# A change to a kernel

A Trainium2 kernel in Tile. Each change is traced through the code before it is run; then its result is given, and at the end why.

## The inputs

From the reference program:

~~~python
kernel_name = 'mk_gnn_resnorm_d2_gnn_r8_1fa59f'
~~~

The reference program's inputs, by name, type and shape:

~~~text
x: float32 [6250, 128]
src: int32 [100000]
dst: int32 [100000]
edge_attr_128: float32 [100000, 128]
edge_weight: float32 [100000]
L0_gnn_W1: float32 [128, 128]
L0_gnn_b1: float32 [128]
L0_gnn_W2: float32 [128, 128]
L0_gnn_b2: float32 [128]
L1_gnn_fc_w: float32 [128, 128]
L1_gnn_fc_r_w: float32 [128, 128]
L1_gnn_attn_w: float32 [1, 384]
L1_gnn_loop_w: float32 [128, 128]
~~~

## The kernel

This version passes the check below. Parts that the changes do not touch are left out, as marked.

~~~python
from contextlib import ExitStack
import concourse.bass as bass
import concourse.tile as tile
from concourse import mybir
from concourse.bass import ds
from concourse.masks import make_identity
from concourse._compat import with_exitstack
F32 = mybir.dt.float32
BF16 = mybir.dt.bfloat16
I32 = mybir.dt.int32
AF = mybir.ActivationFunctionType
OP = mybir.AluOpType
AX = mybir.AxisListType
DVE = mybir.EngineType.DVE
PSUM = bass.MemoryType.PSUM
DRAM = bass.MemoryType.DRAM
P = 128
# ... lines 18 to 21 left out
TC = 16
CC = P * TC
NL = CC // P
WC = 144
# ... lines 26 to 30 left out
TE = 4
# ... lines 32 to 34 left out
def gnn_kernel(ctx, tc, x, src, dst, ea, ew, W1, b1, W2, b2, fcw, fcrw, attn, loopw, out):
    nc = tc.nc
    N, D = x.shape
    E = src.shape[0]
    assert D == P
    NB = -(-N // P)
    NP = max(N + WC, NB * P)
# ... lines 42 to 47 left out
    CF, crem = divmod(E, CC)
    assert crem % TC == 0 and CC <= 2 * crem
    NC = CF + 1
    assert 9 <= NC <= 64
    batches, c0 = [], 0
# ... lines 53 to 56 left out
    NT = len(batches)
    GP = N // P // 4
    BP = 4 * GP
    HB = BP // 2
    G = GP + GS
    F = 5
    GE, NBE = G + G % 2, NB + NB % 2
    NF = GE * F + GS
# ... lines 65 to 74 left out
    const = ctx.enter_context(tc.tile_pool(name="const", bufs=1))
# ... lines 76 to 79 left out
    dram = ctx.enter_context(tc.tile_pool(name="dram", bufs=1, space=DRAM))
    keep = ctx.enter_context(tc.tile_pool(name="keep", bufs=1))
# ... lines 82 to 84 left out
    zd = dram.tile([N, D], F32, name="zd")
# ... lines 86 to 99 left out
    WJ = WC + J
    iota_i = ed.tile([P, WJ], I32, name="iota_i")
    nc.gpsimd.iota(iota_i, pattern=[[1, WJ]], base=0, channel_multiplier=0)
    iota = const.tile([P, WJ], F32, name="iota")
# ... lines 104 to 118 left out
    nc.gpsimd.iota(iotap_i, pattern=[[0, 2]], base=0, channel_multiplier=1)
# ... lines 120 to 130 left out
    before = const.tile([P, P], F32, name="before")
    behind = const.tile([P, P], F32, name="behind")
# ... lines 133 to 148 left out
    wfrT = const.tile([P, D], F32, name="wfrT")
# ... lines 150 to 162 left out
    place = keep.tile([P, NL // 8, NC], F32, name="place")
# ... lines 164 to 166 left out
    blks = keep.tile([P, NC, NL], BF16, name="blks")
    dots = keep.tile([P, NC, TC], F32, name="dots")
    asr = keep.tile([P, NC * NL + 2], F32, name="asr")
    same = keep.tile([P, NT, P + 1], BF16, name="same")
# ... lines 171 to 176 left out
    def load_rows(eng, to, of, spread=True):
# ... lines 178 to 188 left out
    def store_blocks(eng, table, of, b0, n):
        b1_ = min(b0 + n, NB)
        full = min(b1_, NB - 1)
# ... lines 192 to 195 left out
    def load_blocks(to, of):
        full = (NB - 1) * P
# ... lines 198 to 205 left out
    def twice(of):
        return of[..., None].to_broadcast([*of.shape, 2])
    def equal_to(out, of, n, row=iotab):
        row = row[:, :n].rearrange("p (h d) -> p h d", d=2)
        some = [P, of.shape[1], n // 2, 2]
# ... lines 211 to 213 left out
        some = [P, TC, k, GE // 2, 2]
# ... lines 215 to 217 left out
    def parts(to, of, eng, copy=nc.vector.tensor_copy):
# ... lines 219 to 226 left out
    def load_some(eng, to, of, b0, n):
        full = min(b0 + n, NB - 1)
# ... lines 229 to 232 left out
    def transpose_blocks(pool, to, of, first=0, count=NB):
# ... lines 234 to 254 left out
        ps = ps_pool.tile([NB, P], F32, name="mm")
# ... lines 256 to 262 left out
        at = slice(b0 * P, b0 * P + row.shape[-1])
# ... lines 264 to 269 left out
        at = slice(b0 * P, min((b0 + n) * P, N))
        nc.vector.tensor_scalar(acc[:, at], acc[:, at], cols[:, 0:1], 0.0, op0=OP.add, op1=OP.max)
    def scaled(acc, pool):
        rows = [by_dinv(acc, b0, 4, pool) for b0 in range(0, NB, 4)]
# ... lines 274 to 282 left out
    def dinv_row(b0, n, pool, bufs=2):
# ... lines 284 to 286 left out
        nc.sync.dma_start(row[:, :w], flat[None, b0 * P : b0 * P + w].to_broadcast([P, w]))
        return row[:, :w]
    def table_of(inT, w, table, hot, acc, pool, wp, beside=None):
        nc.vector.memset(acc[:, N:], 0.0)
        dinv_rows = {}
        def row_ahead(b0):
            if b0 < NB:
                dinv_rows[b0] = dinv_row(b0, 4, wp, 4 if hot is not None else 2)
        for k in range(0, 12 if hot is not None else 4, 4):
            row_ahead(k)
        for b0 in range(0, NB, 4):
            some = blocks[b0 : b0 + 4]
            n = sum(nb for _, nb in some)
            at = slice(b0 * P, b0 * P + n)
            row = dinv_rows.pop(b0)
            row_ahead(b0 + (12 if hot is not None else 4))
# ... lines 303 to 307 left out
            st = wp.tile([P, 4, D], F32, name="rows", bufs=3)
            if beside:
                for b, nb in some:
                    nc.scalar.activation(st[:nb, b - b0, :], ps[:nb, b - b0, :], AF.Copy, scale=dinv[:nb, b : b + 1])
            else:
                for p, k in whole(some, b0):
                    of = slice(b0 + k.start, b0 + k.stop)
                    nc.vector.tensor_tensor(st[:p, k, :], ps[:p, k, :],
                                            dinv[:p, of, None].to_broadcast([p, k.stop - k.start, D]), op=OP.mult)
            store_blocks(nc.sync, table, st, b0, 4)
            if hot is not None and b0 < BP:
                split_parts(hot[:, b0 : b0 + 4], st, wp)
            nc.vector.tensor_mul(acc[:, at], psT[:, :n], row)
            if beside:
                beside()
# ... lines 323 to 341 left out
    def whole(some, b0):
        n = sum(nb == P for _, nb in some)
        return [(P, slice(0, n))] * (n > 0) + [(some[-1][1], slice(n, n + 1))] * (n < len(some))
    def x1_of(acc, b0, n, xp, pool, to_hot):
        some = blocks[b0 : b0 + n]
        w = sum(nb for _, nb in some)
        at = slice(b0 * P, b0 * P + w)
        xt = xp.tile([P, 4, D], F32, name="xt")
        load_some(nc.sync, xt, x, b0, n)
        scale = by_dinv(acc, b0, n, xp)
        next(scale)
        yield
        next(scale, None)
        nc.scalar.activation(acc[:, at], acc[:, at], AF.Sigmoid, bias=cols[:, 1:2])
        yield
        ps = pool.tile([P, 4, D], F32, name="mm")
# ... lines 358 to 362 left out
        yield from normed(xt, some, b0, xp)
        store_blocks(nc.sync, x1d, xt, b0, n)
        yield
        x1T = xp.tile([P, 512], F32, name="x1T")
        ps = pool.tile([P, 512], F32, name="mm")
        for b, nb in some:
            nc.tensor.transpose(ps[:, (b - b0) * P : (b - b0) * P + nb], xt[:nb, b - b0, :], ident[:nb, :nb])
        nc.scalar.copy(x1T[:, :w], ps[:, :w])
        yield
        st = xp.tile([P, 4, D], F32, name="zrows")
        for k0 in range(0, len(some), 2):
# ... lines 374 to 376 left out
                k = b - b0 - k0
                nc.tensor.matmul(ps[:nb, k, :], x1T[:, (b - b0) * P : (b - b0) * P + nb], wfT, start=True, stop=True)
            for p, k in whole(two, b0 + k0):
                to = slice(k0 + k.start, k0 + k.stop)
                nc.scalar.copy(st[:p, to, :], ps[:p, k, :D])
                nc.vector.tensor_copy(asd[:p, b0 + to.start : b0 + to.stop, :], ps[:p, k, D:])
        store_blocks(nc.sync, zd, st, b0, n)
        yield
        ps = pool.tile([P, 512], F32, name="mm")
        nc.tensor.matmul(ps[:, :w], wfl, x1T[:, :w], start=True, stop=True)
        nc.scalar.copy(acc[:, at], ps[:, :w])
        if to_hot and b0 < BP:
            m = min(n, BP - b0)
            part = xp.tile([P, 4, 3, D], BF16, name="part", bufs=1)
            nc.scalar.copy(part[:, :m, 0, :], st[:, :m])
            yield
            left = xp.tile([P, 4, D], F32, name="low")[:, :m]
            nc.vector.tensor_sub(left, st[:, :m], part[:, :m, 0, :])
            nc.vector.tensor_copy(part[:, :m, 1, :], left)
            nc.vector.tensor_sub(part[:, :m, 2, :], left, part[:, :m, 1, :])
# ... lines 397 to 403 stand in the diff
        for b, nb in some:
            of = slice(b * P, b * P + nb)
            if sum_r is not None:
                nc.tensor.matmul(agg[:nb, b - b0, :], sum_r[:, of], wfrT, start=True, stop=False)
            nc.tensor.matmul(agg[:nb, b - b0, :], sum_x[:, of], ident, start=sum_r is None, stop=True)
        for p, k in whole(some, b0):
            nc.vector.scalar_tensor_tensor(fin[:p, k, :], agg[:p, k, :], 0.0, fin[:p, k, :], op0=OP.max, op1=OP.add)
        yield
        yield from normed(fin, some, b0, xp)
        store_blocks(nc.sync, out, fin, b0, n)
    class Pieces:
        def __init__(self, start):
            self.ahead = [(min((b0 + n) * P, N), start(b0, n)) for b0, n in groups]
            self.at = None
            next(self.ahead[0][1])
        def go(self, low, steps):
            while steps > 0:
                if self.at is None:
                    if not self.ahead or self.ahead[0][0] > low:
                        return
                    self.at = self.ahead.pop(0)[1]
                    if self.ahead:
                        next(self.ahead[0][1])
                if next(self.at, self) is self:
                    self.at = None
                steps -= 1
        def finish(self):
            left = [self.at] * (self.at is not None) + [piece for _, piece in self.ahead]
            self.at, self.ahead = None, []
            while left:
                left = [piece for piece in left if next(piece, self) is not self]
    def pick(c, mask, hot, ps_g, wp, gots=4):
        rows = []
        for g0 in range(0, GP, 4):
            n = min(4, GP - g0)
            ps = ps_g.tile([P, 4, D], F32, name="g")
            for g in range(n):
                for k in range(3):
                    for q in range(4):
                        picked = nc.tensor.matmul(ps[32 * q : 32 * q + 32, g, :],
                                         mask[:, (g0 + g) * P + 32 * q : (g0 + g) * P + 32 * q + 32],
                                         hot[:, 4 * (g0 + g) + q, k, :], start=k == 0, stop=k == 2)
            got = wp.tile([P, 4, D], F32, name="got", bufs=gots)
            for g in range(n):
                nc.scalar.activation(got[:, g, :], ps[:, g, :], AF.Copy, scale=swt[:, c, g0 + g : g0 + g + 1])
            rows += [got[:, g, :] for g in range(n)]
            if g0 + 8 <= GP:
                most = picked
        return rows, most, picked
    def bring(c, table, wp, fars, behind=None):
        rows = []
        for g in range(GS):
            got = wp.tile([P, D], F32, name="far", bufs=fars)
            brought = nc.gpsimd.indirect_dma_start(
                out=got, out_offset=None, in_=table[:, :],
                in_offset=bass.IndirectOffsetOnAxis(ap=sidx[:, c, g : g + 1], axis=0))
            if behind is not None:
                tc.add_manual_dep(brought.ins, behind.ins.name,
                                  mybir.DependencyInfo(mybir.DependencyClass.Sync, mybir.DependencyReason.DATA),
                                  reason="rows by DMA beside the sums behind it")
            rows.append(got)
        return rows
    def sum_masks(c, wp, halved=True, nears=2):
        NEAR = GP * WC
        wm = wp.tile([P, NEAR + FARS], F32, name="wm")
        fb = wp.tile([P, FARS], BF16, name="fb", bufs=nears)
        if halved:
            wb = wp.tile([P, NEAR], BF16, name="wb", bufs=nears)
            equal_to(wb.rearrange("p (g w) -> p g w", w=WC), sdst[:, c, :GP], WC, iota1)
            half = GP // 2 * WC
            for n0 in (0, half):
                nc.scalar.copy(wm[:, n0 : n0 + half], wb[:, n0 : n0 + half])
        else:
            nc.vector.tensor_tensor(wm[:, :NEAR].rearrange("p (g w) -> p g w", w=WC),
                                    iota[:, None, 1 : WC + 1].to_broadcast([P, GP, WC]),
                                    sdst[:, c, :GP, 0:1].to_broadcast([P, GP, WC]), op=OP.is_equal)
        masks_ = [(0, wm[:, g * WC : g * WC + WC]) for g in range(GP)]
        if c < CF:
            some = [P, GS, FW // 2, 2]
            nc.vector.tensor_tensor(fb.rearrange("p (g h d) -> p g h d", g=GS, d=2),
                                    fiota.rearrange("p g (h d) -> p g h d", d=2),
                                    sdst[:, c, GP:, None, :].to_broadcast(some), op=OP.is_equal)
        at = 0
        for g, (n0, w) in enumerate(far_parts[c]):
            m, b = wm[:, NEAR + at : NEAR + at + w], fb[:, at : at + w]
            if c >= CF:
                nc.vector.tensor_tensor(b, iota[:, 1 + n0 : 1 + n0 + w],
                                        sdst[:, c, GP + g, 0:1].to_broadcast([P, w]), op=OP.is_equal)
            nc.scalar.activation(m, b, AF.Copy, scale=swt[:, c, GP + g : GP + g + 1])
            masks_.append((n0, m))
            at += w
        return masks_
    def scatter(held, ps_w):
        rows, wm = held
        ps = ps_w.tile([P, WC], F32, name="win")
        for g, (row, (n0, m)) in enumerate(zip(rows, wm)):
            done = nc.tensor.matmul(ps[:, n0 : n0 + m.shape[-1]], row, m, start=g == 0, stop=g == len(rows) - 1)
            if g == 0:
                begun = done
        return ps, begun
    def add_in(acc, c, sums):
        ps, _ = sums
        at = cbase_of(c)
        nc.vector.tensor_add(acc[:, ds(at, WC)], acc[:, ds(at, WC)], ps)
# ... lines 508 to 513 left out
    with tc.tile_pool(name="prep", bufs=1) as prep, tc.tile_pool(name="ps_p", bufs=3, space=PSUM) as ps_mm, \
            tc.tile_pool(name="ps_s", bufs=2, space=PSUM) as ps_sm:
        dst_i = prep.tile([NC, CC], I32, name="dst_i")
# ... lines 517 to 527 left out
        for to, of in ((w1, W1), (w2, W2), (wf, fcw), (wfr, fcrw), (wl, loopw)):
# ... lines 529 to 619 left out
        ps = ps_mm.tile([P, 4, D], F32, name="mm")
# ... lines 621 to 630 left out
    hot_pool = hotp.enter_context(tc.tile_pool(name="hot", bufs=1))
    deg3 = hot_pool.tile([P, NP], F32, name="deg3", tag="hot")[0:3, :]
    acc1 = accp1.tile([P, NP], F32, name="acc1", tag="A")
    BATCH = 7
    sorts, c0 = [], 0
# ... lines 636 to 641 left out
    sp = sorting.enter_context(tc.tile_pool(name="sort", bufs=2))
# ... lines 643 to 654 left out
    def plan_batch(at, c0, n):
        cs = range(c0, c0 + n)
        some = slice(c0, c0 + n)
        of = {}
# ... lines 659 to 674 left out
        def add_up(c):
            oh, a2, a4, a8 = of.pop(("count", c))
            ps = ps_r.tile([P, 2, 512], F32, name="r")
            for h in range(2):
                ks = slice(h * HB, h * HB + HB)
                full = ps[:, h, : HB * TC].rearrange("p (k t) -> p k t", t=TC)
# ... lines 681 to 722 left out
            of["slots"] = sp.tile([P, BATCH, NF], F32, name="slots")
# ... lines 724 to 726 left out
        def spread_edges(c):
            rec2 = of.pop(("rec2", c))
            ohm = sp.tile([P, TC, P], BF16, name="ohm")
# ... lines 730 to 732 left out
            put = sp.tile([P, TC, NF + NF % 2], BF16, name="put")
# ... lines 734 to 737 left out
        def gather_slots(c):
            ohm, put = of.pop(("put", c))
# ... lines 740 to 743 left out
        def keep_slots():
            slots = of["slots"]
            field = slots[:, :n, : GE * F].rearrange("p c (f g) -> p c f g", f=F)[:, :, :, :G]
            of["sr"] = sr = sp.tile([P, BATCH * GP], BF16, name="sr")
# ... lines 748 to 755 left out
            nc.tensor.matmul(ps[: n * GP, :], of.pop("sr")[:, : n * GP], identb, start=True, stop=True)
# ... lines 757 to 778 left out
    at = 0
    for c0, n in sorts:
        at = plan_batch(at, c0, n)
    done = [0]
# ... lines 783 to 799 left out
    with tc.tile_pool(name="xs0", bufs=1) as xp, tc.tile_pool(name="ps_d", bufs=2, space=PSUM) as ps_mm, \
            tc.tile_pool(name="ps_dw", bufs=2, space=PSUM) as ps_w, tc.tile_pool(name="ps_dd", bufs=1, space=PSUM) as ps_dd:
# ... lines 802 to 809 left out
        with tc.high_priority():
            for c0 in range(0, NC, 7):
                n = min(7, NC - c0)
                ms = xp.tile([P, 7, WJ], BF16, name="dm", bufs=2)
# ... lines 814 to 817 left out
                    ps = ps_w.tile([3, WC], F32, name="win")
# ... lines 819 to 833 left out
    hot = hot_pool.tile([P, BP, 3, D], BF16, name="hot", tag="hot")
    with tc.tile_pool(name="tab1", bufs=1) as xp, tc.tile_pool(name="ps_t1", bufs=5, space=PSUM) as ps_mm:
        table_of(acc1, w1, g1, hot, acc1, ps_mm, xp, lambda: sort_to(min(done[0] + 1, len(plan))))
    TL = TC - TE
    def dots_of(et, c0, n, ts):
        some = [(P, c0, min(n, CF - c0))] * (c0 < CF) + [(crem // TC, CF, 1)] * (c0 + n > CF)
        for p, c, m in some:
            part = et[:p, c - c0 : c - c0 + m]
# ... lines 842 to 851 left out
    def early_dots(pool):
        ets, late = {}, slice(TL, TC)
        def load(c):
            if c < NC:
                ets[c] = pool.tile([P, 1, TE, D], F32, name="ee")
# ... lines 857 to 865 left out
    with tc.tile_pool(name="conv", bufs=2) as wp, tc.tile_pool(name="ps_g", bufs=3, space=PSUM) as ps_g, \
            tc.tile_pool(name="ps_w", bufs=2, space=PSUM) as ps_w:
# ... lines 868 to 872 left out
        pieces = Pieces(lambda b0, n: layer1_of(acc1, b0, n, wp))
        held, win = None, None
        with tc.manual_schedule():
            for c in range(NC):
                to = steps_now(c)
                sort_to(done[0] + (to - done[0]) // 3)
                rows, _, picked = pick(c, mask, hot, ps_g, wp, 6)
# ... lines 880 to 886 left out
                if held is not None:
                    win = scatter(held, ps_w)
                held = rows, wm
# ... lines 890 to 898 left out
    acc2 = leftB.enter_context(tc.tile_pool(name="accp2", bufs=1)).tile([P, NP], F32, name="acc2")
    first = ctx.enter_context(ExitStack())
    edge_rows = ctx.enter_context(ExitStack())
    kp = first.enter_context(tc.tile_pool(name="slots2", bufs=3))
    slots_of = {}
    def load_mask(c):
        if c < NC:
            slots_of[c] = kp.tile([P, GP * P], BF16, name="mask")
            nc.sync.dma_start(slots_of[c], masks[c])
    load_mask(0)
    load_mask(1)
    ap_ = edge_rows.enter_context(tc.tile_pool(name="arp", bufs=2))
    ets = {}
    def load_chunk(c):
        if c < NC:
            ets[c] = ap_.tile([P, 1, TL, D], F32, name="et")
            load_edges(ets[c], c, 1, slice(0, TL))
    load_chunk(0)
    with tc.tile_pool(name="tab2", bufs=2) as wp, tc.tile_pool(name="ps_t", bufs=6, space=PSUM) as ps_mm:
        table_of(acc1, w2, g2, hot, acc2, ps_mm, wp)
        for _ in ahead:
# ... lines 920 to 923 left out
    with tc.tile_pool(name="conv2", bufs=2) as wp, tc.tile_pool(name="rows2", bufs=1) as rp, tc.tile_pool(name="x1p", bufs=2) as xp, \
            tc.tile_pool(name="ps_g2", bufs=4, space=PSUM) as ps_g, \
            tc.tile_pool(name="ps_w2", bufs=2, space=PSUM) as ps_w, tc.tile_pool(name="ps_m2", bufs=2, space=PSUM) as ps_mm:
        def row_work():
            h_i = rp.tile([P, NT, P + 2], I32, name="h_i", tag="i")
            nc.vector.memset(h_i, -1)
            for b, (c0, n) in enumerate(batches):
                at = lambda r: (c0 * NL + r - 1) * P - 1
                rows = [r for r in range(n * NL + 2) if at(r) >= 0 and at(r) + P + 2 <= E]
# ... lines 933 to 958 left out
            nc.vector.tensor_reduce(odd[:NC, 0:1], falls[:, : CC - 1], AX.X, OP.max)
# ... lines 960 to 971 left out
            nc.vector.tensor_tensor(dp, dp, off[:, :, None].to_broadcast([NC, NL // 2, 2 * P]), op=OP.subtract)
            offc = rp.tile([NC, NL // 2], F32, name="offc")
            nc.vector.tensor_tensor(offc, off, off[:, 0:1].to_broadcast([NC, NL // 2]), op=OP.subtract)
            yield
            nc.vector.tensor_reduce(odd[:NC, 2:3], d_f, AX.X, OP.max)
            nc.vector.tensor_scalar(odd[:NC, 2:3], odd[:NC, 2:3], float(WS), None, op0=OP.is_ge)
            yield
            by_partition(ps_mm, lambda t, ps: nc.scalar.copy(rels[:, :, t], ps), lambda t: ds_[:, t, :])
            ps = ps_mm.tile([P, NL // 8, 64], F32, name="mm")
            for s in range(NL // 2):
                q = s % 4
                nc.tensor.matmul(ps[WS * q : WS * q + WS, s // 4, :NC], offc[:, s : s + 1].to_broadcast([NC, WS]),
                                 ident[:NC, :NC], start=True, stop=True)
            nc.vector.tensor_scalar(place, ps[:, :, :NC], iotaq, None, op0=OP.add)
            yield
            s_i = rp.tile([NC, CC], I32, name="s_i", tag="i")
# ... lines 988 to 990 left out
            s_b = rp.tile([NC, CC], BF16, name="s_b", tag="b")
# ... lines 992 to 994 left out
            s_j = rp.tile([NC, CC], I32, name="s_j", tag="i")
# ... lines 996 to 1000 left out
            by_partition(ps_mm, lambda t, ps: nc.scalar.copy(blks[:, :, t], ps), lambda t: ds_[:, t, :])
        rows_of = row_work()
        nc.gpsimd.memset(asd, 0.0)
        pieces = Pieces(lambda b0, n: x1_of(acc2, b0, n, xp, ps_mm, True))
        held = None
        with tc.manual_schedule():
            far = bring(0, g2, wp, 15)
            for c in range(NC):
                ready = lows[max(c - 1, 0)]
                load_mask(c + 2)
                load_chunk(c + 1)
                rows, most, _ = pick(c, slots_of.pop(c), hot, ps_g, wp, 6)
                rows += far
                if c + 1 < NC:
                    far = bring(c + 1, g2, wp, 15, most)
                if held is not None:
                    win = scatter(held, ps_w)
                new = rows, sum_masks(c, wp, halved=False)
                pieces.go(ready, 1)
                dots_of(ets.pop(c), c, 1, slice(0, TL))
                next(rows_of, None)
                pieces.go(ready, 1)
                if held is not None:
                    add_in(acc2, c - 1, win)
                held = new
            for _ in rows_of:
                pass
            load_mask(0)
            load_mask(1)
            add_in(acc2, NC - 1, scatter(held, ps_w))
            pieces.finish()
# ... lines 1032 to 1036 left out
    with tc.tile_pool(name="look", bufs=2) as lp, tc.tile_pool(name="conv3", bufs=2) as wp, \
            tc.tile_pool(name="mov", bufs=2) as mp, tc.tile_pool(name="outp", bufs=2) as xp, \
            tc.tile_pool(name="ps_g3", bufs=3, space=PSUM) as ps_g, tc.tile_pool(name="ps_w3", bufs=1, space=PSUM) as ps_w, \
            tc.tile_pool(name="ps_r3", bufs=1, space=PSUM) as ps_r, tc.tile_pool(name="ps_k3", bufs=1, space=PSUM) as ps_k, \
            tc.tile_pool(name="ps_c3", bufs=2, space=PSUM) as ps_c:
        MB = max(n for _, n in batches)
        zero = lp.tile([1, P], F32, name="zero", bufs=1)
# ... lines 1044 to 1046 left out
        a_d = lp.tile([P, 3, J, NB], BF16, name="a_d", bufs=1)
        for j in range(J):
            ps = ps_c.tile([P, 3, NB], F32, name="rec")
            nc.tensor.matmul(ps, wide[:, P + j : 2 * P + j], adp[:, 1, :, :NB], start=True, stop=j == 0)
            if j:
                nc.tensor.matmul(ps, wide[:, j : P + j], adp[:, 1, :, 1:], start=False, stop=True)
            nc.scalar.copy(a_d[:, :, j, :], ps)
        rks = {}
        HC, AHEAD = CC // 2, 4
        def sources(i):
            if i < 2 * NC:
                rks[i] = lp.tile([P, HC], BF16, name="rk", bufs=AHEAD + 2)
                nc.sync.dma_start(rks[i], srow[i // 2, None, i % 2 * HC : (i % 2 + 1) * HC].to_broadcast([P, HC]))
        def span(b):
            c0, n = batches[b]
            return c0 + (b > 0), min(c0 + n, NC - 1)
        fours = [(c, min(4, c1 + 1 - c)) for c0, c1 in map(span, range(NT)) for c in range(c0, c1 + 1, 4)]
        dks = {}
        def load_ends():
            if fours:
                c0, n = fours.pop(0)
                dks[c0] = lp.tile([P, 4 * P], BF16, name="dk")
                nc.sync.dma_start(dks[c0][:, : n * P],
                                  drow[c0 : c0 + n, :].rearrange("(o c) p -> o (c p)", o=1).to_broadcast([P, n * P]))
# ... lines 1071 to 1083 stand in the diff
            one = lp.tile([P, 2, TC, J], F32, name="one", bufs=1)
            nc.vector.tensor_tensor(got[:, :n], ps[:, :n], oh5[:, c0 : c0 + n, None, :].to_broadcast([P, n, J, NK]), op=OP.mult)
            nc.vector.tensor_reduce(near[:, :n, :], got[:, :n], AX.X, OP.add)
            for c in range(0, n, 2):
                m = min(2, n - c)
                two, some = slice(c, c + m), [P, m, TC, J]
                nc.vector.tensor_tensor(one[:, :m], iotab[:, None, None, :J].to_broadcast(some),
                                        dlb[:, c0 + c : c0 + c + m, :, None].to_broadcast(some), op=OP.is_equal)
                nc.vector.tensor_tensor(one[:, :m], one[:, :m], near[:, two, None, :].to_broadcast(some), op=OP.mult)
# ... lines 1093 to 1125 stand in the diff
            bias_ = lp.tile([P, P], F32, name="bias", bufs=1)
            sm_ = lp.tile([P, 4], F32, name="sm")
            e, part, full, bias, sm = (t[:R] for t in (e_, part_, full_, bias_, sm_))
            first, go, end = same[:R, b, :P], same[:R, b, 1:], last[:R, b, :]
            nc.vector.tensor_add(e, ps[:R, :], ad[:R, :])
            nc.vector.scalar_tensor_tensor(e, e, SLOPE, e, op0=OP.mult, op1=OP.max)
            def moved(k, of, way):
                ps = ps_c.tile([P, 1], F32, name="rec")
                nc.tensor.matmul(ps[:R], way[:R, :R], of, start=True, stop=True)
                return ps
            def took(k, ps):
                nc.vector.tensor_copy(sm[:, k : k + 1], ps[:R])
# ... lines 1138 to 1175 stand in the diff
        def all_ends(b):
            if b < NT:
                c0, c1 = span(b)
                for c in range(c0, c1 + 1, 4):
                    yield from ends(c, min(4, c1 + 1 - c))
        def scores():
            yield from all_ends(0)
            for b in range(NT):
                c0, c1 = span(b)
# ... lines 1185 to 1208 stand in the diff
            equal_to(ohg, pg[:, c], GE)
            put = mp.tile([P, TC, 3 * GE], BF16, name="put", bufs=1)
# ... lines 1211 to 1220 stand in the diff
                return
            k = min(NL, -(-(E - c * CC) // P))
            full = k if c < CF else crem // P
            features[c] = ets = []
            for s0 in range(0, k, NL // 2):
                et = mp.tile([P, NL // 2, D], F32, name="et", bufs=4)
                e0, m = c * CC + s0 * P, min(max(full - s0, 0), NL // 2)
                if m:
                    nc.sync.dma_start(et[:, :m, :], ea[e0 : e0 + m * P, :].rearrange("(s p) f -> p s f", p=P))
# ... lines 1230 to 1245 stand in the diff
                    for q in range(4):
                        s = 8 * g + 2 * q + half
                        if s < k:
                            p = P if s < full else crem % P
                            nc.tensor.matmul(ps[WS * q : WS * q + WS, g, :], ms[:p, s, :], ets[g][:p, s % 8, :], start=half == 0,
                                             stop=half == 1 or s + 1 == k)
            sw = mp.tile([P, NL // 8, D], F32, name="sw")
            ng, rest = divmod((k + 1) // 2, 4)
            if ng:
                nc.scalar.copy(sw[:, :ng, :], ps[:, :ng, :])
# ... lines 1256 to 1265 stand in the diff
            sr = mp.tile([P, WC], F32, name="sr")
            nc.scalar.copy(sr, ps)
# ... lines 1268 to 1308 stand in the diff
    SG = max(k for k in range(1, P + 1) if E % k == 0)
    with tc.tile_pool(name="slow", bufs=1) as sl, tc.tile_pool(name="ps_o", bufs=2, space=PSUM) as ps_mm, \
            tc.tile_pool(name="ps_y2", bufs=1, space=PSUM) as ps_m2:
        off = sl.tile([P, NC, GS], F32, name="off")
        wide_ = sl.tile([P, NC, GS], F32, name="wide_")
        for k, cs in enumerate((slice(0, CF), slice(CF, NC))):
            some = [P, cs.stop - cs.start, GS]
            nc.vector.tensor_tensor(off[:, cs, :], sdst[:, cs, GP:, 0], fpart[:, k, 0, None, :].to_broadcast(some), op=OP.subtract)
            nc.vector.tensor_tensor(wide_[:, cs, :], off[:, cs, :], fpart[:, k, 1, None, :].to_broadcast(some), op=OP.is_ge)
        nc.vector.scalar_tensor_tensor(off, off, 0.0, wide_, op0=OP.is_lt, op1=OP.max)
        nc.vector.scalar_tensor_tensor(off, sdst[:, :, GP:, 0], 0.0, off, op0=OP.is_gt, op1=OP.mult)
        nc.vector.tensor_reduce(odd[:, 4:5], off.rearrange("p c g -> p (c g)"), AX.X, OP.max)
        nc.vector.tensor_reduce(odd[:, 6:7], spilled, AX.X, OP.max)
        nc.vector.tensor_scalar(odd[:, 6:7], odd[:, 6:7], float(GS * P), None, op0=OP.is_gt)
        nc.vector.tensor_reduce(odd[:, 7:8], odd[:, 0:7], AX.X, OP.max)
        ps = ps_mm.tile([1, P], F32, name="mm")
        nc.tensor.transpose(ps, odd[:, 7:8], ident)
        any_ = sl.tile([1, 1], F32, name="any_")
        nc.vector.tensor_reduce(any_, ps, AX.X, OP.max)
        nc.vector.tensor_copy(slow_r, any_)
# ... lines 1329 to 1333 left out
        def over_edges(table, acc):
            with tc.For_i(0, E, SG) as e:
                d_i = column(dst, e, I32, "d_i")
                w_e = column(ew, e, F32, "w_e")
                if table is None:
                    rows = ones
                else:
                    s_i = column(src, e, I32, "s_i")
                    rows = sl.tile([SG, D], F32, name="erows")
                    nc.gpsimd.indirect_dma_start(out=rows, out_offset=None, in_=table[:, :],
# ... lines 1344 to 1346 left out
                with tc.For_i(0, NB * P, P) as at:
                    m = sl.tile([SG, P], F32, name="m")
                    nc.vector.tensor_scalar(m, iota[:SG, :P], d_f[:, 0:1], w_e[:, 0:1], op0=OP.is_equal, op1=OP.mult)
                    ps = ps_mm.tile([P, P], F32, name="mm")
                    nc.tensor.matmul(ps, rows[:SG, :], m, start=True, stop=True)
                    nc.vector.tensor_add(acc[:, ds(at, P)], acc[:, ds(at, P)], ps)
                    nc.vector.tensor_scalar_sub(d_f, d_f, float(P))
        def scores(e, with_max):
            d_i = sl.tile([SG, 1], I32, name="d_i")
            s_i = sl.tile([SG, 1], I32, name="s_i")
            nc.sync.dma_start(d_i, dst[ds(e, SG)].rearrange("(e o) -> e o", o=1))
            nc.sync.dma_start(s_i, src[ds(e, SG)].rearrange("(e o) -> e o", o=1))
            two = sl.tile([SG, 2, 2], F32, name="two")
            for k, i in enumerate((s_i, d_i)):
                nc.gpsimd.indirect_dma_start(out=two[:, k, :], out_offset=None, in_=asd_d[:, :],
                                             in_offset=bass.IndirectOffsetOnAxis(ap=i, axis=0))
            er = sl.tile([SG, D], F32, name="er")
            nc.sync.dma_start(er, ea[ds(e, SG), :])
            pr = sl.tile([SG, D], F32, name="pr")
            nc.vector.tensor_mul(pr, er, ar_row[:SG, :])
            sc = sl.tile([SG, 1], F32, name="sc")
            nc.vector.tensor_reduce(sc, pr, AX.X, OP.add)
            nc.vector.tensor_add(sc, sc, two[:, 0, 0:1])
            nc.vector.tensor_add(sc, sc, two[:, 1, 1:2])
            nc.vector.scalar_tensor_tensor(sc, sc, SLOPE, sc, op0=OP.mult, op1=OP.max)
            d_f = sl.tile([SG, 1], F32, name="d_f")
            nc.vector.tensor_copy(d_f, d_i)
            if not with_max:
                return d_f, None, er, sc
            top = sl.tile([SG, 1], F32, name="top")
            nc.gpsimd.indirect_dma_start(out=top, out_offset=None, in_=md[:, :],
                                         in_offset=bass.IndirectOffsetOnAxis(ap=d_i, axis=0))
            nc.vector.tensor_sub(sc, sc, top)
            nc.scalar.activation(sc, sc, AF.Exp)
            zr = sl.tile([SG, D], F32, name="zr")
            nc.gpsimd.indirect_dma_start(out=zr, out_offset=None, in_=zd[:, :],
                                         in_offset=bass.IndirectOffsetOnAxis(ap=s_i, axis=0))
            return d_f, zr, er, sc
        with tc.If(slow > 0):
# ... lines 1386 to 1410 left out
            for b0 in range(0, NB, 4):
                for _ in x1_of(own, b0, 4, sl, ps_mm, False):
# ... lines 1413 to 1416 left out
            with tc.For_i(0, E, SG) as e:
                d_f, _, _, sc = scores(e, False)
                with tc.For_i(0, NB, 1) as b:
                    m = sl.tile([SG, 2, P], F32, name="m2")
                    nc.vector.tensor_scalar(m[:, 0, :], iota[:SG, :P], d_f[:, 0:1], sc[:, 0:1], op0=OP.is_equal, op1=OP.mult)
# ... lines 1422 to 1453 left out
def kernel(**inputs):
# ... lines 1455 to 1459 left out
    for name in _INS:
        a = _np.ascontiguousarray(inputs[name])
        arrays[f"in_{name}_dram"] = a
        args.append(nc.dram_tensor(f"in_{name}_dram", a.shape, mybir.dt.from_np(a.dtype), kind="ExternalInput").ap())
# ... lines 1464 to 1468 left out
~~~

## The check

Each version is built for the chip and then run in the instruction-level simulator with its race detector on. The run must end, and the outputs must be finite and agree with the reference within bounds. A version can fail by a data race, a semaphore race, a deadlock, NaN or inf, wrong values, a read of memory that it has not written, or a refusal by the build. The simulator fills memory that was never written with NaN and refuses most reads of bytes that still belong to an earlier tile. Tile gives a tile its slot at its first write; tiles of one tag take their slots in the order in which the code first writes them, while other ready work may be reordered; a deadlock over slots is found when the kernel is built.

## Change 1, to the kernel above

~~~diff
--- before.py
+++ after.py
@@ -397,7 +397,7 @@
             nc.sync.dma_start(hz[:, b0 : b0 + m], part[:, :m])
     def out_of(sum_x, sum_r, b0, n, xp, pool, tag):
         some = blocks[b0 : b0 + n]
-        fin = xp.tile([P, 4, D], F32, name="fin", bufs=1)
+        fin = xp.tile([P, 4, D], F32, name="fin", bufs=2)
         load_some(nc.sync, fin, x1d, b0, n)
         yield
         agg = pool.tile([P, 4, D], F32, name="agg", tag=tag)
@@ -1071,13 +1071,13 @@
         def ends(c0, n):
             dk = dks.pop(c0)
             nc.vector.tensor_scalar(dk[:, : n * P], dk[:, : n * P], iotap, None, op0=OP.is_equal)
+            yield
             ps = ps_c.tile([P, 4, J, NK], F32, name="rec")
             for c in range(n):
                 lo = blos[c0 + c]
                 for k in range(3):
                     nc.tensor.matmul(ps[:, c], dk[:, c * P : (c + 1) * P], a_d[:, k, :, lo : lo + NK], start=k == 0, stop=k == 2)
             load_ends()
-            yield
             got = lp.tile([P, 4, J, NK], F32, name="got", bufs=1)
             near = lp.tile([P, 4, J], F32, name="near", bufs=1)
             adg = lp.tile([P, 4, TC], F32, name="adg")
@@ -1093,33 +1093,45 @@
                 nc.vector.tensor_reduce(adg[:, two], one[:, :m], AX.X, OP.add)
             nc.vector.tensor_add(adg[:, :n], dots[:, c0 : c0 + n, :], adg[:, :n])
             nc.sync.dma_start(adgd[P + c0 * CC : P + (c0 + n) * CC].rearrange("(c p t) -> p c t", p=P, t=TC), adg[:, :n])
-        def starts(c):
-            for h in range(2):
-                of = slice(h * NL // 2, (h + 1) * NL // 2)
-                sources(2 * c + h + AHEAD)
-                mk = rks.pop(2 * c + h)
+            yield
+        hits, looked = {}, []
+        def look_ahead(i):
+            if i < 2 * NC:
+                mk = rks.pop(i)
                 nc.vector.tensor_scalar(mk, mk, iotap, None, op0=OP.is_equal)
                 ohb = lp.tile([P, NL // 2, NBE], BF16, name="ohb")
                 blk2 = lp.tile([P, NL // 2, 2], BF16, name="blk2")
-                nc.scalar.copy(blk2, twice(blks[:, c, of]))
+                nc.scalar.copy(blk2, twice(blks[:, i // 2, i % 2 * NL // 2 : (i % 2 + 1) * NL // 2]))
                 equal_to(ohb, blk2, NBE)
+                hits[i] = mk, ohb
+        def look_back():
+            for i, ps, ohb in looked:
+                sel = lp.tile([P, NL // 2, NB], F32, name="sel")
+                nc.vector.tensor_mul(sel, ps, ohb[:, :, :NB])
+                nc.vector.tensor_reduce(asr[:, 1 + i * NL // 2 : 1 + (i + 1) * NL // 2], sel, AX.X, OP.add)
+            looked.clear()
+        def starts(c):
+            for i in (2 * c, 2 * c + 1):
+                sources(i + AHEAD)
+                look_back()
+                mk, ohb = hits.pop(i)
                 ps = ps_k.tile([P, NL // 2, NB], F32, name="k")
                 for s in range(NL // 2):
                     for k in range(3):
                         nc.tensor.matmul(ps[:, s, :], mk[:, s * P : (s + 1) * P], adp[:, 0, k, :NB], start=k == 0, stop=k == 2)
+                looked.append((i, ps, ohb))
+                look_ahead(i + 1)
                 yield
-                sel = lp.tile([P, NL // 2, NB], F32, name="sel")
-                nc.vector.tensor_mul(sel, ps, ohb[:, :, :NB])
-                nc.vector.tensor_reduce(asr[:, 1 + c * NL + of.start : 1 + c * NL + of.stop], sel, AX.X, OP.add)
         ready = {}
         def softmax(b):
             c0, n = batches[b]
             R = n * NL + 2
+            look_back()
             ad = lp.tile([P, P], F32, name="ad", bufs=1)
             nc.sync.dma_start(ad[:R, :], adgd[c0 * CC : c0 * CC + R * P].rearrange("(r j) -> r j", j=P))
+            yield
             ps = ps_c.tile([P, P], F32, name="rec")
             nc.tensor.transpose(ps[:R, :], asr[:, c0 * NL : c0 * NL + R], ident)
-            yield
             e_ = lp.tile([P, P], F32, name="e", bufs=1)
             part_ = lp.tile([P, P], F32, name="part", bufs=1)
             full_ = lp.tile([P, P], F32, name="full", bufs=1)
@@ -1138,38 +1150,35 @@
             def spread(of, k):
                 nc.vector.tensor_tensor(of, of, end, op=OP.mult)
                 nc.vector.tensor_tensor_scan(full[:, ::-1], go[:, ::-1], of[:, ::-1], 0.0, op0=OP.mult, op1=OP.add)
-                ps = moved(k, full[:, 0:1], behind)
                 yield
-                took(k, ps)
+                took(k, moved(k, full[:, 0:1], behind))
                 nc.vector.tensor_tensor_scan(full[:, ::-1], go[:, ::-1], of[:, ::-1], sm[:, k : k + 1], op0=OP.mult, op1=OP.add)
             nc.vector.tensor_scalar(bias, first, 1.0, BIG, op0=OP.subtract, op1=OP.mult)
             nc.vector.tensor_tensor_scan(part, bias, e, -BIG, op0=OP.add, op1=OP.max)
-            ps = moved(0, part[:, P - 1 :], before)
-            yield
-            took(0, ps)
+            yield
+            took(0, moved(0, part[:, P - 1 :], before))
             nc.vector.tensor_tensor_scan(part, bias, e, sm[:, 0:1], op0=OP.add, op1=OP.max)
             yield from spread(part, 1)
             nc.vector.tensor_sub(e, e, full)
             nc.scalar.activation(e, e, AF.Exp)
             yield
             nc.vector.tensor_tensor_scan(part, first, e, 0.0, op0=OP.mult, op1=OP.add)
-            ps = moved(2, part[:, P - 1 :], before)
-            yield
-            took(2, ps)
+            yield
+            took(2, moved(2, part[:, P - 1 :], before))
             nc.vector.tensor_tensor_scan(part, first, e, sm[:, 2:3], op0=OP.mult, op1=OP.add)
             yield from spread(part, 3)
             nc.vector.tensor_scalar_max(full, full, 1.0)
             nc.vector.reciprocal(full, full)
             nc.vector.tensor_mul(e, e, full)
             nc.sync.dma_start(shd[c0 * CC : (c0 + n) * CC].rearrange("(r j) -> r j", j=P), e_[1 : R - 1, :])
+            yield
             ps = ps_c.tile([P, P], F32, name="rec")
             nc.tensor.transpose(ps[:, :R], e, ident[:R, :R])
             al = lp.tile([P, MB, TC], F32, name="al", bufs=1)
             nc.sync.dma_start(al[:, :n, :], shd[c0 * CC : (c0 + n) * CC].rearrange("(c p t) -> p c t", p=P, t=TC))
-            yield
-            yield
             aw = lp.tile([P, MB * NL], F32, name="aw")
             nc.scalar.copy(aw[:, : n * NL], ps[:, 1 : R - 1])
+            yield
             al3 = lp.tile([P, MB, TC, 3], BF16, name="al3")
             parts(lambda k: al3[:, :n, :, k], al[:, :n, :], nc.vector)
             ready[b] = al3, aw.rearrange("p (c s) -> p c s", s=NL)
@@ -1185,24 +1194,30 @@
                 for c in range(c0, c1 + 1):
                     yield from starts(c)
                 rest = softmax(b)
-                next(rest)
-                yield
-                yield from all_ends(b + 1)
+                if b:
+                    next(rest)
+                    yield
+                    yield from all_ends(b + 1)
                 yield from rest
                 yield
-        with tc.high_priority():
-            for i in range(AHEAD):
-                sources(i)
-            for _ in range(2):
-                load_ends()
-            steps = scores()
-            next(steps)
+                if b == 0:
+                    yield from all_ends(1)
+        def steps_for(b):
+            c0, c1 = span(b)
+            fours_ = lambda b: -(-(span(b)[1] + 1 - span(b)[0]) // 4) if b < NT else 0
+            return 2 * (c1 + 1 - c0) + 9 + 2 * (fours_(b + 1) + (b == 1) * fours_(1))
+        for i in range(AHEAD):
+            sources(i)
+        for _ in range(2):
+            load_ends()
+        look_ahead(0)
+        steps = scores()
         for b0 in range(0, BP, GP):
             nc.scalar.dma_start(hot[:, b0 : b0 + GP], hz[:, b0 : b0 + GP])
         def deal(count):
             for _ in range(count):
                 next(steps, None)
-        def shares(c, al3, i):
+        def share_masks(c, al3, i):
             ohm = mp.tile([P, TC, P], BF16, name="ohm", bufs=1)
             equal_to(ohm, pm[:, c], P)
             ohg = mp.tile([P, TC, GE], BF16, name="ohg", bufs=1)
@@ -1211,10 +1226,13 @@
             al2 = mp.tile([P, TC, 3, 2], BF16, name="al2")
             nc.scalar.copy(al2, twice(al3[:, i]))
             spread_out(put, ohg, al2, 3)
+            return ohm, put
+        def share_sums(c, ohm, put):
             ps = ps_c.tile([P, 3, GE], F32, name="rec")
             for t in range(TC):
-                nc.tensor.matmul(ps, ohm[:, t, :], put[:, t, :], start=t == 0, stop=t == TC - 1)
+                done = nc.tensor.matmul(ps, ohm[:, t, :], put[:, t, :], start=t == 0, stop=t == TC - 1)
             nc.vector.tensor_reduce(swt[:, c, :], ps[:, :, :G].rearrange("p k g -> p g k"), AX.X, OP.add)
+            return done
         features = {}
         def load_features(c):
             if c == NC:
@@ -1230,16 +1248,21 @@
                 if s0 <= full < min(k, s0 + NL // 2):
                     nc.sync.dma_start(et[: crem % P, m, :], ea[e0 + m * P : E, :])
                 ets.append(et)
-        def edge_sums(c, aw, i):
-            k = min(NL, -(-(E - c * CC) // P))
-            full = k if c < CF else crem // P
-            ets = features.pop(c)
+        def edge_masks(c, aw, i):
             ms = mp.tile([P, NL, WS], F32, name="ms", bufs=1)
             mb = mp.tile([P, NL, WS], BF16, name="mb", bufs=1)
             rel2 = mp.tile([P, NL, 2], BF16, name="rel2")
             nc.scalar.copy(rel2, twice(rels[:, c]))
             equal_to(mb, rel2, WS)
             nc.vector.tensor_mul(ms, mb, aw[:, i, :, None].to_broadcast([P, NL, WS]))
+            pl = mp.tile([P, NL // 8, WC], F32, name="pl", bufs=1)
+            nc.vector.tensor_tensor(pl, iota[:, None, :WC].to_broadcast([P, NL // 8, WC]),
+                                    place[:, :, c : c + 1].to_broadcast([P, NL // 8, WC]), op=OP.is_equal)
+            return ms, pl
+        def edge_sums(c, ms):
+            k = min(NL, -(-(E - c * CC) // P))
+            full = k if c < CF else crem // P
+            ets = features.pop(c)
             ps = ps_r.tile([P, NL // 8, D], F32, name="r")
             for g in range(NL // 8):
                 for half in range(2):
@@ -1256,10 +1279,7 @@
             if rest:
                 nc.scalar.copy(sw[: WS * rest, ng, :], ps[: WS * rest, ng, :])
             return sw, [P] * ng + ([WS * rest] if rest else [])
-        def in_place(c, sw, sizes):
-            pl = mp.tile([P, NL // 8, WC], F32, name="pl", bufs=1)
-            nc.vector.tensor_tensor(pl, iota[:, None, :WC].to_broadcast([P, NL // 8, WC]),
-                                    place[:, :, c : c + 1].to_broadcast([P, NL // 8, WC]), op=OP.is_equal)
+        def in_place(pl, sw, sizes):
             ps = ps_c.tile([P, WC], F32, name="rec")
             for g, p in enumerate(sizes):
                 nc.tensor.matmul(ps, sw[:p, g, :], pl[:p, g, :], start=g == 0, stop=g == len(sizes) - 1)
@@ -1268,41 +1288,51 @@
             return sr
         pieces = Pieces(lambda b0, n: out_of(acc2, None, b0, n, xp, ps_c, "rec"))
         held = None
-        load_features(0)
-        for b, (c0, n) in enumerate(batches):
+        batch_of = [b for b, (_, n) in enumerate(batches) for _ in range(n)]
+        def share_of(c):
+            b = batch_of[c]
             while b not in ready:
                 deal(1)
-            al3, aw = ready[b]
-            more = 2 * (batches[b + 1][1] + 1) + 12 if b + 1 < NT else 0
-            done, points = 0, 0
-            for c in range(c0, c0 + n):
+            return share_masks(c, ready[b][0], c - batches[b][0])
+        with tc.manual_schedule():
+            load_features(0)
+            shared = share_of(0)
+            behind_ = share_sums(0, *shared)
+            for c in range(NC):
+                b = batch_of[c]
+                c0, n = batches[b]
+                if c == c0:
+                    more, done, points = steps_for(b + 1) if b + 1 < NT else 0, 0, 0
                 def beside():
                     nonlocal done, points
                     points += 1
                     to = min(more, -(-more * points // (4 * max(n - 1, 1))))
                     deal(to - done)
                     done = to
-                shares(c, al3, c - c0)
+                load_mask(c + 2)
+                load_features(c + 1)
+                ms, pl = edge_masks(c, ready[b][1], c - c0)
+                sums = sum_masks(c, wp)
                 beside()
-                load_mask(c + 2)
-                rows, _, _ = pick(c, slots_of.pop(c), hot, ps_g, wp)
-                edges_ = edge_sums(c, aw, c - c0)
-                load_features(c + 1)
-                beside()
-                sums = sum_masks(c, wp)
-                win = None
+                far = bring(c, zd, wp, 11, behind_)
                 if held is not None:
                     win = scatter(held, ps_w)
-                rows += bring(c, zd, wp, 11, win and win[1])
-                new = [*rows, wfrT], [*sums, (0, in_place(c, *edges_))]
+                edges_ = edge_sums(c, ms)
+                if c + 1 < NC:
+                    shared = share_of(c + 1)
                 beside()
+                sr = in_place(pl, *edges_)
+                rows, _, _ = pick(c, slots_of.pop(c), hot, ps_g, wp, 3)
                 if held is not None:
                     add_in(acc2, c - 1, win)
-                held = new
+                beside()
                 pieces.go(lows[c], 1)
                 beside()
-        add_in(acc2, NC - 1, scatter(held, ps_w))
-        pieces.finish()
+                if c + 1 < NC:
+                    behind_ = share_sums(c + 1, *shared)
+                held = [*rows, *far, wfrT], [*sums, (0, sr)]
+            add_in(acc2, NC - 1, scatter(held, ps_w))
+            pieces.finish()
     first.close()
     leftB.close()
     hotp.close()
~~~

### Trace

1. The diff, in order.
 - `fin` goes from bufs 1 to 2.
 - `ends` yields before its matmuls and again after its DMA.
 - `starts` splits into `look_ahead` (tags rk, ohb, blk2), matmuls into `ps_k`, and `look_back` (sel, asr).
 - `softmax` moves its yields around the `rec` tiles.
 - `scores` treats batch 0 apart, and `steps_for` counts steps.
 - `high_priority` goes; `look_ahead(0)` is added.
 - `shares`, `edge_sums` and `in_place` split into masks and sums (ohm, put, ms, pl).
 - The chunk loop is reordered inside `tc.manual_schedule()`; `pick` gets 3 `got` buffers, and `bring` is tied to `behind_`.

2. Space. `fin` [P,4,D] F32 is 4*128*4 = 2048 bytes, so it adds 2 KiB. `got` has the same shape and falls from the default 4 to 3, giving 2 KiB back. Both pools live in the same `with`, so the net is zero. PSUM is 3+1+1+1+2 = 8 banks, as before.

3. Under a fixed order, does the `rk` tag (AHEAD+2 = 6) hold? The start loads 0..3, and `look_ahead(0)` pops 0. Trip i=0 loads 4, uses mk 0, then prepares 1. At trip i the live tiles are i..i+4, five of them. Slot reuse falls on tile i-2 at the earliest, whose matmuls are already issued. At i = 2*NC-1 both guards `i < 2 * NC` stop. Spans run 0..n, then c0+1 onward, without a gap, so `hits.pop(i)` always finds what `look_ahead(i + 1)` left.

4. `ohb` (bufs 2) stays in `looked` over a yield. At trip i, `look_back()` reads ohb i-1 before `look_ahead(i + 1)` writes into that slot; ohb i holds the other. `ps_k` has one buffer: `look_back()` also precedes the new matmuls. The slices with NL=16 are 0:8 and 8:16, and asr gets 1+8i..9+8i, the old columns. The last half of a span is still pending when `softmax(b)` starts, but its `look_back()` precedes the transpose of asr. No stale column follows.

5. Can a `rec` tile (bufs 2) remain open across a yield, so that a third one blocks? In `ends`, the matmul and the read `nc.vector.tensor_tensor(got...` now share a step. In `softmax`, `ad` is followed by a yield, then transpose and `tensor_add(e, ...)` together; each `took(k, moved(...))` is one call; the last transpose is read by `nc.scalar.copy(aw...` before the yield. `share_sums`, `in_place` and the `agg` of `out_of` each write and read without a yield between. Every `rec` is consumed before the next is begun.

6. Data for `softmax(0)`: it reads adgd through chunk n; `all_ends(0)` covers span(0) = 0..n. `all_ends(1)` now follows batch 0 and precedes `softmax(1)`, and the `fours` order 0, 1, 2 is kept. `load_ends` reuses a dk slot only after the matmuls that read it.

7. Does `steps_for` overrun, so that al3 of b+2 (bufs 2) asks for a slot that batch b still reads? Yields of one softmax: after ad, before the first took, in spread, after exp, before the second took, in spread, after shd, after aw: 8. The first is replaced by the explicit yield: 1+7, plus the final yield, makes 9. `starts` gives 2 per chunk and `ends` 2 per four; fours of b+1 run inside batch b, and those of 1 are added for b==1. This equals the formula. The deals reach `more` at point 4(n-1), before the last chunk of a batch of two or more, so `share_of` at the boundary finds ready[b+1]. Only b and b+1 are live in al3 and aw.

8. The chunk loop. `share_sums(0)` precedes chunk 0; `share_sums(c + 1)` ends trip c, so swt[:, c] exists before `sum_masks(c)` and `pick(c)`. `behind_` is chunk c's own last share matmul, already traced when `bring` names it. ohm and put (bufs 1) are written in `share_of(c + 1)` and read by the matmuls at the end of the trip. ms and pl (bufs 1) are read by `edge_sums(c, ms)` and `in_place` before the next `edge_masks`. `et` has 4 buffers: two for c and two for c+1, with those of c-1 already consumed.

9. Is `got` with 3 too small? Here `scatter(held)` precedes `pick(c)`, so one generation is live. The second convolution's manual schedule does `pick(c)` before `scatter(held)` with 6, so two generations fit in 6 and one in 3. `far`: `bring(c)` precedes `scatter(held)`, two generations in 11; the second convolution has three generations in 15, thus GS at most 5, and 10 fit. `wm` needs two and has two. `win` (bufs 1) is scattered and added in the same trip; `sr` is 2 deep, and c-1's is read before c's. Masks c..c+2 fit the 3 slots of `kp`.

10. `fin`: `go` starts a piece and primes the next, so two are live; bufs=2 matches. In `finish`, a third piece would first write `fin` in the first round while the first is unfinished. Can three be left? `groups` and `normed` are left out, so this cannot be counted. The second convolution runs the same `finish` under manual order with `xt` in 2 buffers over the same `groups`, and there readiness is `lows[max(c - 1, 0)]`, later than `lows[c]` here. Its pieces have more steps at two per chunk; here there are fewer at one. That makes a third leftover unlikely, though the point stays open to a small degree.

11. Names: `done` in `share_sums` is local; `more, done, points = ... , 0, 0` unpacks three values and is set at each c0 before `beside` runs; `behind_` does not hide the const tile `behind`. `add_in(c-1)` still precedes `pieces.go(lows[c], 1)`, so out_of reads finished columns. The shd write and the read into `al` go through tracked tiles.

12. The forecast is a pass. The riskiest access is the delayed read of `ps_k` and `ohb`, closed by `look_back()` ahead of the next matmuls and at the head of `softmax`. The remaining doubt is a slot deadlock over `fin` in `finish`.

Verdict before the run: it passes the check (chance of passing: 80 in 100).

### Result

The version passed the check. It also gave the right result on a Trainium2 chip.

## Why change 1 passed

A near version deadlocked:

~~~text
DeadlockException: Deadlock detected!
Tile fin_30326 (needed by I-30327, InstDMACopy from kernel.py::230) is waiting for a slot of tag 'fin' (without tag= or offset=, a tile's tag is its name) of pool 'outp' (bufs=1); all of that tag's slots are held by fin_27258.
If the tiles on a line above must be live at the same time, raise bufs= for their tag or give some of them another tag.
  line 1495, in kernel: with tile.TileContext(nc) as tc:
~~~

From that version to this one:

~~~diff
--- before.py
+++ after.py
@@ -398,5 +398,5 @@
     def out_of(sum_x, sum_r, b0, n, xp, pool, tag):
         some = blocks[b0 : b0 + n]
-        fin = xp.tile([P, 4, D], F32, name="fin", bufs=1)
+        fin = xp.tile([P, 4, D], F32, name="fin", bufs=2)
         load_some(nc.sync, fin, x1d, b0, n)
         yield
@@ -1323,5 +1323,5 @@
                 beside()
                 sr = in_place(pl, *edges_)
-                rows, _, _ = pick(c, slots_of.pop(c), hot, ps_g, wp)
+                rows, _, _ = pick(c, slots_of.pop(c), hot, ps_g, wp, 3)
                 if held is not None:
                     add_in(acc2, c - 1, win)
~~~

The place most open to failure is the `fin` tag of pool `outp`. Inside `tc.manual_schedule()` the code's own order must be able to run. `Pieces.go` pops a piece and at once primes the following one with `next(self.ahead[0][1])`. That first step runs `load_some(nc.sync, fin, x1d, b0, n)`, the first write of the following `fin`. The popped piece still needs its own `fin` for the `scalar_tensor_tensor`, `normed` and `store_blocks(nc.sync, out, fin, b0, n)`, all traced later. So two tiles are live together.

With `bufs=1` the second load waits for a slot that only later instructions of the first piece can free. The near version's message says this: `fin_30326`, needed by a DMA copy, waits while `fin_27258` holds all slots of tag 'fin' (bufs=1). `bufs=2` gives the primed piece its slot. The rule comes from the code's priming order together with the message's statement of slots.

The other differing line, `pick(..., 3)`, lowers `got` from the default 4. `scatter(held, ps_w)` consumes the previous rows before `pick` writes new ones, and the message names only `fin`. The two changes are 2 KiB each and offset each other. Three buffers are enough if one `pick` makes no more than three `got` tiles.

The trace in hindsight. Step 10 decided it: `go` primes the next piece, "so two are live; bufs=2 matches", which is what the near version's message shows.

Step 7's count holds. The new `softmax` yields after `ad`, before the first took, in spread 1, after Exp, before the second took, in spread 3, after shd and after `aw`: eight, and the first `next(rest)` consumes one, so 1+7+1=9 does stand for later batches.

Step 10's doubt about a third leftover in `finish` rested on left-out `groups` and `normed`; the pass settles that this build finds no such deadlock. Step 9's counts of `got` and `far` leaned on the second convolution's buffers; the pass agrees with them.

To carry over. When a loop is put under a fixed manual schedule, count for each tag how many tiles are first written before the oldest one's last reader is traced, including generators primed one ahead, and compare that with `bufs`.
